# A change to a kernel

A Trainium2 kernel in raw Bass. Each change is traced through the code before it is run; then its result is given, and at the end why.

## The inputs

From the reference program:

~~~python
kernel_name = 'mk_prb_d1_jaxref_r2_1632b0'
~~~

The reference program's inputs, by name, type and shape:

~~~text
L0_attn_x: float32 [8, 1024, 512]
L0_attn_wq: float32 [512, 16, 32]
L0_attn_wk: float32 [512, 16, 32]
L0_attn_wv: float32 [512, 16, 32]
L0_attn_wo: float32 [512, 512]
L0_attn_omega: float32 [128, 32]
L0_attn_ln1_g: float32 [512]
L0_attn_ln1_b: float32 [512]
L0_attn_w1: float32 [512, 2048]
L0_attn_b1: float32 [2048]
L0_attn_w2: float32 [2048, 512]
L0_attn_b2: float32 [512]
L0_attn_ln2_g: float32 [512]
L0_attn_ln2_b: float32 [512]
L0_ffn_W_r: float32 [512, 512]
L0_ffn_W_k: float32 [512, 512]
L0_ffn_W_v: float32 [512, 512]
L0_ffn_mu_r: float32 [512]
L0_ffn_mu_k: float32 [512]
~~~

## The kernel

This version passes the check below. Parts that the changes do not touch are left out, as marked.

~~~python
import concourse.bass as bass
from concourse import mybir
from collections import namedtuple
from contextlib import ExitStack, nullcontext
FP32 = mybir.dt.float32
FP32R = mybir.dt.float32r
ALU = mybir.AluOpType
ACT = mybir.ActivationFunctionType
AX = mybir.AxisListType
P = 128
D = 512
H = 16
KD = D // H
M = 128
FF = 2048
NC = D // P
HC = P // KD
FC = FF // P
KW = KD + 2
TG = 2
GT = TG * P
W = D
# ... lines 23 to 29 stand in the diff
          ("act_k21", 2048), ("qT", 4096), ("qT_lo", 4096), ("ka_hi", 4096), ("ka_lo", 4096), ("gate", 4096),
          ("squares", 2048), ("pick", 2048), ("o", 4096), ("xb", 4096), ("y", 4096), ("omegaT", 512),
# ... lines 32 to 38 stand in the diff
            ("t3_4_lo", 1024), ("t3_5_hi", 1024), ("t3_5_lo", 1024), ("t3_6_hi", 1024), ("t3_6_lo", 1024),
            ("t3_7_lo", 1024), ("hs", 2048))
# ... lines 41 to 57 left out
KEYS_OVER = (("wk_hi", "wk_hi", 0), ("wk_lo", "wk_lo", 0), ("wq_hi", "wr_hi", 0), ("wq_lo", "wr_lo", 0),
             ("wv_hi", "wv_hi", 0), ("wv_lo", "wv_lo", 0), ("xT0_hi", "wo_hi", 0), ("xT0_lo", "wo_hi", 4096),
             ("xT1_hi", "wo_lo", 0), ("xT1_lo", "wo_lo", 4096), ("xin", "gate", 0), ("xn", "xb", 0),
# ... lines 61 to 67 stand in the diff
SHARED = (("wk_hi", (P, NC, D), FP32R), ("wk_lo", (P, NC, D), FP32R), ("wr_hi", (P, NC, D), FP32R),
          ("wr_lo", (P, NC, D), FP32R), ("wv_hi", (P, NC, D), FP32R), ("wv_lo", (P, NC, D), FP32R),
# ... lines 70 to 82 left out
class Scope:
    def __init__(self, nc, name, places=None, shared=()):
        self.nc, self.name, self.places, self.shared, self.sems = nc, name, places, shared, []
    def sbuf_tensor(self, name, shape, dt):
        if name in self.shared:
            return nullcontext(self.shared[name])
        if self.places is None:
            return self.nc.sbuf_tensor(self.name + name, shape, dt)
        return nullcontext(self.nc.alloc_sbuf_tensor_at(self.name + name, shape, dt, offset=self.places[name]))
    def psum_tensor(self, name, shape, dt):
        return self.nc.psum_tensor(self.name + name, shape, dt)
    def sem(self, name):
        self.sems.append(self.nc.alloc_semaphore(self.name + name))
        return self.sems[-1]
# ... lines 97 to 102 left out
def lay_out(at, *tensors):
    places = {}
    for name, size in tensors:
        places[name] = at
# ... lines 107 to 109 left out
def tile_of(cols, t):
    return cols.rearrange("p (n t) -> p t n", t=TG)[:, t]
def load_turned(sp, dst, src, loaded):
    for b in range(HC):
        sp.dma_start(dst[b * KD:(b + 1) * KD, :, :].rearrange("p c (a n) -> p c a n", a=HC),
                     src.rearrange("(a i) (c b) n -> b i c a n", a=HC, b=HC)[b]).then_inc(loaded, 16)
class Bank:
    def __init__(self, mem, ctx, name):
        self.t = ctx.enter_context(mem.psum_tensor(name, [P, W], FP32))
        self.full = mem.sem(name + "_full")
        self.free = mem.sem(name + "_free")
BankAt = namedtuple("BankAt", "t")
class Pair:
    def __init__(self, mem, ctx, name, shape):
        self.hi = ctx.enter_context(mem.sbuf_tensor(name + "_hi", shape, FP32R))
        self.lo = ctx.enter_context(mem.sbuf_tensor(name + "_lo", shape, FP32R))
    def __getitem__(self, key):
        return (self.hi[key], self.lo[key])
def f32(ap):
    return ap.bitcast(FP32)
def wait(eng, sem, value):
    if isinstance(value, int) and value <= 0:
        return
    eng.wait_ge(sem, value)
def wait_alone(eng, sem, value, passed):
    wait(eng, sem, value)
    eng.sem_inc(passed, 1)
def product(pe, out, stationary, moving, start, stop):
    for n, (a, b) in enumerate(TERMS):
        last = pe.matmul(out, stationary[a], moving[b], start=start and n == 0,
                         stop=stop and n == len(TERMS) - 1)
    return last
def halves(bank):
    return bank.t[:, :].rearrange("p (a n) -> p a n", a=2)
def by_half(bank):
    return bank[:, :].rearrange("p (a n) -> p a n", a=2)
def by_head(bank):
# ... lines 147 to 152 stand in the diff
    pool.memset(ident[:, :], 0.0).then_inc(made, 1)
    pool.wait_ge(made, 1)
    pool.affine_select(out=ident[:, :], in_=ident[:, :], compare_op=ALU.not_equal, fill=1.0, base=0,
                       pattern=[[-1, P]], channel_multiplier=1).then_inc(made, 1)
def split_weights(mem, ctx, name, weights, stages, banks=(), ident=None):
# ... lines 158 to 174 left out
    def load(sp, part=every):
# ... lines 176 to 180 left out
    def turn(pe, part=every):
# ... lines 182 to 191 left out
    def hi(act, part=every):
# ... lines 193 to 200 left out
    def lo(dve, part=every):
# ... lines 202 to 207 left out
class Norm:
    def __init__(self, mem, ctx, name, eps):
        def sb(n, shape):
            return ctx.enter_context(mem.sbuf_tensor(f"{name}_{n}", shape, FP32))
# ... lines 212 to 214 left out
        self.base = sb("base", [P, TG])
# ... lines 216 to 281 left out
def keys_pass(nc, places, shared, early, wo, w_r, w_k, w_v, mu_r, mu_k, x, wq, wk, wv, omega, xn_d, xT_d, u_d, kv_d, n_batches, groups_per_batch):
    G = n_batches * groups_per_batch
    GB = groups_per_batch
    x_g, xn_g = by_group(x), by_group(xn_d)
    mem = Scope(nc, "keys_", places, {name: shared[name] for name in ("omegaT", "ident", "sq_all")})
    ctx = ExitStack()
    with ctx:
        def sb(name, shape, dt=FP32):
            return ctx.enter_context(mem.sbuf_tensor(name, shape, dt))
        def sem(name):
            return mem.sem(name)
        w = {n: Pair(mem, ctx, "w" + n, [P, NC, D]) for n in "qkv"}
        omT = sb("omegaT", [P, M])
        ident = sb("ident", [P, P])
# ... lines 296 to 324 left out
        turn = ctx.enter_context(mem.psum_tensor("turn", [P, W], FP32))
        turn_halves = turn[:, :].rearrange("p (a n) -> p a n", a=2)
        feat = [Bank(mem, ctx, f"feat{j}") for j in range(HC)]
        k_bank, q_bank, v_bank = (ring[1], ring[0]), (ring[2], ring[1]), (ring[2], ring[1])
        sp_passed, pool_passed = sem("sp_passed"), sem("pool_passed")
# ... lines 330 to 664 left out
        def _(pe):
# ... lines 666 to 669 left out
            def do(job, n, g, b, i):
# ... lines 671 to 691 left out
                if job in ("q", "k", "v"):
# ... lines 693 to 695 left out
                    if job == "k":
                        bank, full = k_bank[n], k_full[n]
# ... lines 698 to 703 left out
                    if job == "q":
                        bank, full = q_bank[n], q_full[n]
# ... lines 706 to 709 left out
                    if job == "v":
                        bank, full = v_bank[n], v_full[n]
# ... lines 712 to 782 left out
            last_groups(do, do_next, PE_KEYS_END)
# ... lines 784 to 796 stand in the diff
        def sb(name, shape, dt=FP32):
            return ctx.enter_context(mem.sbuf_tensor(name, shape, dt))
        def sem(name):
            return mem.sem(name)
        w = {n: Pair(mem, ctx, "w" + n, [P, NC, D]) for n in ("k", "r", "v", "o")}
        omT = sb("omegaT", [P, M])
        ident = sb("ident", [P, P])
        mask = sb("mask", [P, NC])
        pick = sb("pick", [P, NC, M], FP32R)
        gain, offset = sb("gain", [P, D]), sb("offset", [P, D])
        mu = sb("mu", [P, 2, NC])
# ... lines 808 to 813 stand in the diff
        mixed = sb("mixed", [P, NC, GT])
        mix = [Pair(mem, ctx, f"mix{n}", [P, NC, GT]) for n in range(2)]
# ... lines 816 to 820 left out
        below_parts = sb("below_parts", [P, TG, HC, 2, H], FP32R)
        belowT = sb("belowT", [P, GT], FP32R)
        pT = [sb(f"pT{j}_hi", [P, 2 * GT]) for j in range(HC)]
        kvz = sb("kvz_hi", [P, NC, HC, 2 * KD])
        kv_in = sb("kv_in", [P, NC, HC, KW])
# ... lines 826 to 829 left out
        oT = Pair(mem, ctx, "oT", [P, NC, GT])
        norm = Norm(mem, ctx, "n1", EPS1)
        part = sb("part", [P, 4, D // 2])
        part_out = [sb("part_out", [P, 3, 2, D // 2], FP32R), sb("part_last", [P, 1, 2, D // 2], FP32R)]
        turn = ctx.enter_context(mem.psum_tensor("turn", [P, W], FP32))
        feat = [Bank(mem, ctx, f"feat{j}") for j in range(HC)]
        num = Bank(mem, ctx, "num")
        gated = [Bank(mem, ctx, f"gated{t}") for t in range(TG)]
        sp_passed = sem("sp_passed")
        mask_made, pick_ready = sem("mask_made"), sem("pick_ready")
        consts_loaded = sem("consts_loaded")
        q_loaded, x_loaded, xb_loaded = (early.q_loaded, sem("q_loaded1")), early.x_loaded, sem("xb_loaded")
# ... lines 842 to 845 left out
        act_k2_ready, ka_hi, ka_ready = sem("act_k2_ready"), sem("ka_hi"), sem("ka_ready")
        k_full, k_free = [sem(f"k_full{n}") for n in range(2)], [sem(f"k_free{n}") for n in range(2)]
        r_full, r_free = [sem(f"r_full{n}") for n in range(2)], [sem(f"r_free{n}") for n in range(2)]
        out_full, out_free = [sem(f"out_full{n}") for n in range(2)], [sem(f"out_free{n}") for n in range(2)]
        wo_full, wo_free = [sem(f"wo_full{n}") for n in range(2)], [sem(f"wo_free{n}") for n in range(2)]
        r_stored = sem("r_stored")
# ... lines 852 to 856 left out
        oT_hi, oT_ready = sem("oT_hi"), sem("oT_ready")
# ... lines 858 to 869 stand in the diff
                    ("r", 0, 0), ("exp", 0, 0), ("mix", 0, 1), ("r", 1, 0), ("oT", 0, -1),
                    ("num", 0, 0), ("exp", 1, 0), ("num", 1, 0), ("mix", 1, 1), ("num", 2, 0),
                   ("part_hi", 0, 0)]
        POOL_BODY = [("diff", 0, 1), ("k", 0, 0), ("k", 1, 0), ("norm", 0, -2), ("mix", 0, 1), ("oT", 0, -1),
# ... lines 874 to 880 stand in the diff
        OF_BATCH = {"kv": 0, "part_load": 0, "part_sums": 0, "part_hi": 1, "part_lo": 2, "part_store": 3}
# ... lines 882 to 893 left out
        def load_kv(sp, b):
            sp.dma_start(kv_in[:, :, :, :].rearrange("p c j k -> p (c j k)"), kv_d[b]).then_inc(kv_loaded, 16)
        def sync(sp):
# ... lines 897 to 900 left out
            def do(job, n, g, b, i):
# ... lines 902 to 928 left out
                if job == "rden_store":
                    wait_alone(sp, rden_ready, g + 1, sp_passed)
                    sp.dma_start(rden_d[g].rearrange("j c (q n) -> (j c q) n", n=2 * KD // 2), rden[:, :])\
                        .then_inc(rden_stored, 16)
                if job == "rep_load":
                    wait_alone(sp, rden_stored, 16 * g + 16, sp_passed)
# ... lines 935 to 939 left out
                if job == "xb":
                    wait(sp, wo_free[0], g)
                    if not (isinstance(g, int) and g == 0):
                        wait_alone(sp, wo_free[1], g, sp_passed)
                    sp.dma_start(xb[:, :, :], xn_g[g]).then_inc(xb_loaded, 16)
                if job == "store_r":
                    for t in range(TG):
                        sp.wait_ge(out_free[t], g + 1)
                    sp.dma_start(r_g[g], gate[:, :, :]).then_inc(r_stored, 16)
# ... lines 949 to 954 stand in the diff
            pool.memset(mask[:, :], 0.0).then_inc(mask_made, 1)
            norm.init(pool)
            for k, at in enumerate(j * (KD + 1) + s * H for j in range(HC) for s in range(2)):
# ... lines 958 to 1061 left out
        def vector(dve):
            def do(job, n, g, b, i):
# ... lines 1064 to 1095 left out
                if job == "exp" and n == 0 or job == "hi":
                    for j in range(HC):
                        dve.wait_ge(e_ready[j], 2 * g + n + 1)
                        wait(dve, num.full, NC * g + 2 * n)
                        dve.tensor_scalar(pT[j][:, :], feat[j].t[:, :], FLOOR, None, ALU.add).then_inc(feat[j].free, 1)
# ... lines 1101 to 1107 left out
                if job == "out":
                    dve.wait_ge(out_full[n], g + 1)
                    dve.scalar_tensor_tensor(out=gate[:, n, :], in0=gate[:, n, :], scalar=1.0, in1=gated[n].t[:, :],
                                             op0=ALU.add, op1=ALU.mult).then_inc(out_free[n], 1)
                if job == "wo":
                    dve.wait_ge(wo_full[n], g + 1)
# ... lines 1114 to 1121 stand in the diff
                    wait(dve, norm.ready, g)
                    norm.reduce(dve, g, [y[:, t, :] for t in range(TG)])
# ... lines 1124 to 1130 left out
        def tensor(pe):
            def rows(j):
                return slice(j * KD, (j + 1) * KD)
            def do(job, n, g, b, i):
                if job == "max":
                    pe.wait_ge(q_loaded[g % 2], 64 * (g // 2) + 64)
                    for c in range(NC):
                        for j in range(HC):
                            if c == 0:
                                wait(pe, feat[j].free, 4 * g + n)
# ... lines 1141 to 1152 left out
                if job == "feat":
                    for c in range(2):
# ... lines 1155 to 1163 left out
                        for j in range(HC):
                            last = pe.matmul(feat[j].t[:, cols], pick[rows(j), 2 * n + c, :], belowT[rows(j), :],
                                             start=False, stop=True)
                            if c == 1:
                                last.then_inc(feat[j].full, 1)
                if job == "num":
                    if n == 0:
                        pe.wait_ge(kvz_ready, 2 * b + 2)
                    wait(pe, num.free, NC * g + n)
                    for j in range(HC):
                        pe.wait_ge(feat[j].free, 4 * g + 3 + n // 2)
                    for part in range(2):
                        for j in range(HC):
                            last = pe.matmul(num.t[rows(j), part * GT:(part + 1) * GT],
                                             kvz[:, n, j, part * KD:(part + 1) * KD],
                                             pT[j][:, n % 2 * GT:(n % 2 + 1) * GT], start=True, stop=True)
                    last.then_inc(num.full, 1)
                if job == "wo":
# ... lines 1182 to 1188 stand in the diff
                    pe.wait_ge(mix_ready, 2 * g + 1)
                    wait(pe, out_free[n], g)
                    wait(pe, wo_free[n], g - 1)
# ... lines 1192 to 1204 left out
                if job == "out":
                    pe.wait_ge(ka_ready, 2 * g + 2)
                    pe.wait_ge(r_free[n], g + 1)
                    for c in range(NC):
                        last = product(pe, gated[n].t[:, :], ka[:, c, n * P:(n + 1) * P], w["v"][:, c, :],
                                       start=c == 0, stop=c == NC - 1)
                    last.then_inc(out_full[n], 1)
            run(pe, do, PE_BODY)
# ... lines 1213 to 1221 stand in the diff
    HB = 4
    NQ = 3
    Q = D // 2
    mem = Scope(nc, "ffn_", places)
    ctx = ExitStack()
    with ctx:
        def sb(name, shape, dt=FP32):
            return ctx.enter_context(mem.sbuf_tensor(name, shape, dt))
        def sem(name):
            return mem.sem(name)
        wa = [Pair(mem, ctx, f"wa{n}", [P, NC, 2 * P]) for n in range(NH)]
        wb = [Pair(mem, ctx, f"wb{n}", [P, 2, D]) for n in range(NH)]
        t3 = [Pair(mem, ctx, f"t3_{n}", [P, Q]) for n in range(NH)]
        tq = [sb(f"tq{n}", [P, 2, 2, Q], FP32R) for n in range(NQ)]
# ... lines 1236 to 1241 stand in the diff
        r_in = sb("r_in", [P, TG, D])
        yT = Pair(mem, ctx, "yT", [P, NC, GT])
# ... lines 1244 to 1246 left out
        ht = [Pair(mem, ctx, f"ht{n}", [P, 7, P]) for n in range(2)]
        norm = Norm(mem, ctx, "n2", EPS1)
# ... lines 1249 to 1259 stand in the diff
        raw_hi, raw_lo, s_made, s_hi, s_lo = sem("raw_hi"), sem("raw_lo"), sem("s_made"), sem("s_hi"), sem("s_lo")
        part_loaded = [sem(f"part_loaded{n}") for n in range(2)]
# ... lines 1262 to 1264 left out
        sum_ready, normed, gained, offsets = sem("sum_ready"), sem("normed"), sem("gained"), sem("offsets")
# ... lines 1266 to 1276 left out
        loaded = [sem(f"w3_loaded{n}") for n in range(len(stages))]
# ... lines 1278 to 1284 stand in the diff
                    ("w1", 7, 0), ("hs", 7, 0), ("w1", 0, 1), ("hs", 0, 1)]
        DVE_BODY = [("w1", 1, 0), ("hs", 1, 0), ("stats", 0, -1), ("w1", 2, 0), ("hs", 2, 0), ("w1", 3, 0), ("hs", 3, 0),
                    ("final", 0, -1), ("yb", 0, 0), ("w1", 4, 0), ("hs", 4, 0), ("w1", 5, 0), ("hs", 5, 0), ("base", 0, 0),
                    ("w1", 6, 0), ("hs", 6, 0),
# ... lines 1289 to 1295 stand in the diff
            for g in range(1, G):
# ... lines 1297 to 1303 left out
        def room(n):
            return ((left.k_full, G), (left.r_full, G), (left.r_full, G), (left.out_full, G), (left.num_full, NC * G),
# ... lines 1306 to 1316 stand in the diff
                        sp.wait_ge(left.mix_ready, 2 * G)
                        sp.wait_ge(left.carried, G + 1)
                        sp.wait_ge(left.part_stored, 32 * NH)
# ... lines 1320 to 1322 left out
                    if n == 0:
                        for dst, src in ((bias2[:, :], row_on_all(b2, D)), (gain[:, :], row_on_all(ln2_g, D)),
                                         (offset[:, :], row_on_all(ln2_b, D)),
                                         (bias1[:, :], b1.rearrange("(c p) -> p c", p=P))):
# ... lines 1327 to 1332 stand in the diff
                        for t in range(TG):
                            sp.wait_ge(result[t].full, 1)
                    for dst, at, a in ((wb[n].hi[:, 0, Q:D], 0, 0), (wb[n].lo[:, 0, Q:D], 0, 1),
                                       (t3[n].hi[:, :], 1, 0), (t3[n].lo[:, :], 1, 1)):
                        sp.dma_start(f32(dst), part_d[n][:, at, a, :]).then_inc(part_loaded[n // HB], 16)
                if job == "t":
                    k = step(g, n)
# ... lines 1340 to 1353 stand in the diff
                        sp.wait_ge(w_split, len(pieces))
                    sp.dma_start(x_in[:, :, :], x_g[g]).then_inc(xr_loaded, 16)
                    sp.dma_start(r_in[:, :, :], r_g[g]).then_inc(xr_loaded, 16)
# ... lines 1357 to 1367 left out
        def gpsimd(pool):
            norm.init(pool)
            def do(job, n, g):
                if job == "base" and g == 0:
                    pool.wait_ge(consts_loaded, 16 * 4)
                    pool.wait_ge(left.feat_full[HC - 1], 4 * G)
# ... lines 1374 to 1392 left out
        def scalar(act):
            def do(job, n, g):
                if job == "weights":
                    act.wait_ge(*room(n))
                    if n == NH - 1:
                        act.wait_ge(left.o_ready, G)
                    for k in (2 * n, 2 * n + 1):
                        act.wait_ge(loaded[k % ns], 16 * (k // ns + 1))
                        act.activation(pieces[k][1][0], stage(k), ACT.Copy).then_inc(rounded, 1)
                if job == "turn":
                    if g == 0:
                        for j in range(HC):
                            act.wait_ge(left.feat_full[j], 4 * G)
                    elif g == 1:
                        for m in range(HB):
                            act.wait_ge(hidden[m].full, NH // HB)
# ... lines 1409 to 1417 stand in the diff
                        act.wait_ge(consts_loaded, 16 * 4)
                    act.wait_ge(bank.full, n // HB + 1)
# ... lines 1420 to 1424 left out
                    last.then_inc(bank.free, 1)
                    act.wait_ge(bank.free, n // HB + 1)
                    if n < HB:
                        act.wait_ge(left.out_full, G)
                        act.wait_ge(left.ka_ready, 2 * G)
                        if n == HB - 1:
                            act.wait_ge(left.r_stored, 16 * G)
                    else:
                        act.wait_ge(used[n % HB], n // HB)
                    act.activation(hT[n % HB].hi[:, :, :], hid[n % 2][:, :, :], ACT.Copy).then_inc(h_hi[n % 2], 1)
# ... lines 1435 to 1455 left out
                if job == "hs":
                    k = step(g, n)
                    act.wait_ge(s_made, 4 * k + 4)
                    act.activation(ht[n % 2].hi[:, 3:7, :], hs[:, :, :], ACT.Copy).then_inc(s_hi, 1)
# ... lines 1460 to 1468 left out
        def vector(dve):
            def do(job, n, g):
                if job == "weights":
                    for k in (2 * n, 2 * n + 1):
                        dve.wait_ge(rounded, k + 1)
                        dve.tensor_tensor(pieces[k][1][1], stage(k), f32(pieces[k][1][0]), ALU.subtract)\
                            .then_inc(w_split, 1)
# ... lines 1476 to 1483 stand in the diff
                                      ALU.subtract).then_inc(h_ready[n % HB], 1)
                elif job == "w1":
# ... lines 1486 to 1489 left out
                    dve.wait_ge(hidden[n % 2].free, bank_use(g, n) + 1)
# ... lines 1491 to 1493 left out
                    dve.tensor_tensor(s3, a11, a21, ALU.subtract).then_inc(s_made, 1)
                    dve.wait_ge(s_made, 4 * k + 1)
                    dve.tensor_tensor(s2, s1, a11, ALU.subtract).then_inc(s_made, 1)
# ... lines 1497 to 1528 left out
                if job == "end":
# ... lines 1530 to 1534 left out
                    else:
                        m = [bank[:, a * Q:(a + 1) * Q] for bank in sums for a in range(2)]
                        part = yb[:, :, :].rearrange("p t (a n) -> p (t a) n", a=2)
# ... lines 1538 to 1559 left out
                if job == "stats" and g == G - 1:
                    dve.wait_ge(offsets, G)
                    for t in range(TG):
                        dve.wait_ge(normed, TG * g + t + 1)
                        dve.tensor_tensor(yb[:, t, :], yb[:, t, :], gain[:, :], ALU.mult).then_inc(gained, 1)
                        dve.wait_ge(gained, g + 1 + t)
                        dve.tensor_tensor(x_in[:, t, :], yb[:, t, :], x_in[:, t, :], ALU.add).then_inc(done, 1)
            def rest():
                run(dve, do, DVE_BODY, (("w1", 0, 1), ("hs", 0, 1)))
                do("stats", 0, G - 1)
# ... lines 1570 to 1592 stand in the diff
                            pe.wait_ge(left.feat_free[n], 4 * G)
                    wait(pe, bank.free, bank_use(g, n))
# ... lines 1595 to 1598 left out
                    last.then_inc(bank.full, 1)
                if job == "w2" and g == 0:
                    pe.wait_ge(h_ready[n % HB], n // HB + 1)
                    pe.wait_ge(w_split, 2 * n + 2)
                    for t in range(TG):
                        if n == 0:
                            pe.wait_ge(left.belowT_ready, G)
                            pe.wait_ge(left.num_free, NC * G)
# ... lines 1607 to 1609 left out
                        if n == NH - 1:
                            last.then_inc(result[t].full, 1)
                    if n < NH - HB:
                        last.then_inc(used[n % HB], 1)
                elif job == "w2":
# ... lines 1615 to 1622 left out
                    for m, (q, right) in enumerate(((2, b11), (0, b21), (1, t4), (3, t1), (4, t3[n][:, :]), (5, t2), (6, b22))):
                        if n == 0 and g == 1 and m in (2, 4):
                            pe.wait_ge(hidden[m // 2 + 1].free, NH // HB)
# ... lines 1626 to 1641 left out
        return Programs(sync, gpsimd, scalar, vector, tensor, mem), y_loaded, stored
PE_CROSSING = (("attend", "max", 0, -1), ("attend", "num", 3, -2), ("attend", "k", 0, -1), ("attend", "max", 1, -1),
# ... lines 1644 to 1664 stand in the diff
                ("attend", "num", 0, -1), ("attend", "oT", 0, -2), ("attend", "exp", 1, -1), ("attend", "num", 1, -1), ("ffn", "weights", 0, 0), ("attend", "num", 2, -1),
                ("attend", "num", 3, -1), ("ffn", "turn", 0, 0), ("ffn", "weights", 1, 0), ("ffn", "weights", 2, 0),
                ("attend", "norm", 0, -2), ("ffn", "w1", 0, 0), ("ffn", "w1", 1, 0), ("ffn", "weights", 3, 0),
# ... lines 1668 to 1670 left out
                ("ffn", "turn", 0, 1))
POOL_CROSSING = (("attend", "norm", 0, -3), ("attend", "k", 0, -1), ("attend", "k", 1, -1), ("attend", "oT", 0, -2),
                 ("attend", "stats", 0, -2), ("attend", "norm", 0, -2), ("attend", "oT", 0, -1),
# ... lines 1674 to 1685 stand in the diff
def performer_and_gated_block(nc, x, wq, wk, wv, wo, omega, ln1_g, ln1_b, w1, b1, w2, b2, ln2_g, ln2_b,
                              w_r, w_k, w_v, mu_r, mu_k, out):
    B, S, _ = x.shape
    n_groups = B * S // GT
    rows = [B * S, D]
    x_rows = x.rearrange("b s d -> (b s) d")
    out_rows = out.rearrange("b s d -> (b s) d")
    xn_d = nc.dram_tensor("xn_d", rows, FP32, kind="Internal").ap()
# ... lines 1694 to 1699 stand in the diff
    keys_places, _ = lay_out(alone, *KEYS_LATE)
    ffn_places, late = lay_out(alone, *FFN_ALONE)
    places.update(lay_out(late, *ATTEND_LATE)[0])
# ... lines 1703 to 1707 left out
    early = Early(scope, *[scope.sem(name) for name in Early._fields[1:]])
    shared = {name: nc.alloc_sbuf_tensor_at("shared_" + name, list(shape), dt, offset=places[name])
              for name, shape, dt in SHARED}
    keys_pass(nc, keys_places, shared, early, wo, w_r, w_k, w_v, mu_r, mu_k, x_rows, wq, wk, wv, omega, xn_d, xT_d, u_d, kv_d,
              B, S // GT)
# ... lines 1713 to 1724 stand in the diff
                attend_do(job, n, n_groups + g, B - 1, S // GT + g)
            else:
                ffn_do(job, n, g)
    with nc.Block() as block:
        @block.sync
        def _(sp):
# ... lines 1731 to 1733 left out
            sp.wait_ge(y_loaded, 16 * n_groups)
            sp.wait_ge(stored, 16 * n_groups + 16)
# ... lines 1736 to 1778 left out
~~~

## The check

Each version is built for the chip and then run in the instruction-level simulator with its race detector on. The run must end, and the outputs must be finite and agree with the reference within bounds. A version can fail by a data race, a semaphore race, a deadlock, NaN or inf, wrong values, a read of memory that it has not written, or a refusal by the build. The simulator fills memory that was never written with NaN and refuses most reads of bytes that still belong to an earlier tile.

## Change 1, to the kernel above

~~~diff
--- before.py
+++ after.py
@@ -23,7 +23,8 @@
 KB = 1024
 SBUF_START, SBUF_END = 16512, 229344
 ATTEND = (("wk_hi", 8192), ("wk_lo", 8192), ("wr_hi", 8192), ("wr_lo", 8192), ("mix0_hi", 4096), ("mix0_lo", 4096),
-          ("mix1_hi", 4096), ("mix1_lo", 4096), ("wv_hi", 8192), ("wv_lo", 8192), ("kvz_hi", 8192), ("kvz_lo", 8192),
+          ("mix1_hi", 4096), ("mix1_lo", 4096), ("wv_hi", 8192), ("wv_lo", 8192), ("kvz_hi", 8192), ("kv_in", 2176), ("belowT", 1024),
+          ("below_parts", 1024), ("kvz_spare", 3968),
           ("pT0_hi", 2048), ("pT0_lo", 2048), ("pT1_hi", 2048), ("pT1_lo", 2048), ("pT2_hi", 2048), ("pT3_hi", 2048),
           ("sq_all", 4096), ("wo_hi", 8192), ("wo_lo", 8192), ("raw", 8192), ("oT_hi", 4096),
           ("oT_lo", 4096), ("diff", 4096), ("mixed", 4096), ("xTf", 4128), ("uq", 4096), ("act_k20", 2048),
@@ -32,7 +33,7 @@
           ("omegaT_lo", 512), ("ident", 512), ("mu", 32))
 ATTEND_LATE = (("sq", 128), ("top", 128), ("below", 128), ("den", 128), ("rden", 128), ("mask", 32), ("n1_stats", 64),
                ("n1_mv", 32), ("n1_base", 32), ("n1_negmean", 32), ("n1_power", 32), ("n1_rstd", 32), ("n1_shift", 32),
-               ("gain", 2048), ("offset", 2048), ("kv_in", 2176), ("belowT", 1024), ("below_parts", 1024))
+               ("gain", 2048), ("offset", 2048), ("y_turned", 4096))
 FFN_ALONE = (("hid0", 2048), ("hid1", 2048), ("bias2", 2048), ("gain2", 2048), ("offset2", 2048), ("bias1", 64),
              ("n2_stats", 64), ("n2_base", 32), ("n2_negmean", 32), ("n2_power", 32), ("n2_rstd", 32), ("n2_shift", 32))
 FFN_LATE = (("t3_2_lo", 1024), ("t3_3_hi", 1024), ("t3_3_lo", 1024), ("t3_4_hi", 1024),
@@ -61,7 +62,7 @@
              ("xT_whole", "y", 0), ("uq", "diff", 0), ("uk", "mixed", 0), ("squares0", "xTf", 0),
              ("squares1", "xTf", 2048), ("v_parts0", "uq", 0), ("v_parts1", "ka_hi", 0), ("kT", "qT", 0),
              ("uq_turned", "o", 0), ("q_squares0", "act_k20", 0), ("q_squares1", "act_k21", 0),
-             ("e0", "kvz_hi", 0), ("e1", "kvz_lo", 0), ("pk0", "pT0_hi", 0),
+             ("e0", "kvz_hi", 0), ("e1", "kvz_hi", 8192), ("pk0", "pT0_hi", 0),
              ("pk1", "raw", 0), ("kv_sum0", "mix1_hi", 0),
              ("kv_sum1", "squares", 0), ("omegaT", "omegaT", 0),
              ("ident", "ident", 0))
@@ -147,6 +148,8 @@
     return bank[:, :].rearrange("p (h k) -> p h k", h=H)
 def by_group(dram):
     return dram.rearrange("(g t p) d -> g p t d", t=TG, p=P)
+def by_pairs(dram):
+    return dram.rearrange("(g p t) d -> g p t d", t=TG, p=P)
 def row_on_all(vector, n):
     return vector.rearrange("(a n) -> a n", a=1).broadcast_to([P, n])
 def make_identity(pool, ident, made):
@@ -784,13 +787,13 @@
     end_of(nc, mem)
 AttendLeft = namedtuple("AttendLeft", "mix_full mix_ready carried k_full r_full out_full out_free wo_full wo_free num_full "
                         "num_free o_ready belowT_ready feat_full feat_free ka_ready "
-                        "r_stored y_stored part_stored")
-def attend_pass(nc, places, shared, early, ln1_g, ln1_b, w2, xn_d, xT_d, u_d, kv_d, y_d, r_d,
+                        "r_stored y_stored yT_stored part_stored")
+def attend_pass(nc, places, shared, early, ln1_g, ln1_b, w2, xn_d, xT_d, u_d, kv_d, y_d, yT_d, r_d,
                 den_d, rden_d, part_d, n_batches, groups_per_batch):
     G = n_batches * groups_per_batch
     GB = groups_per_batch
     S = GB * GT
-    xn_g, y_g, r_g = by_group(xn_d), by_group(y_d), by_group(r_d)
+    xn_g, y_g, r_g = by_pairs(xn_d), by_pairs(y_d), by_group(r_d)
     mem = Scope(nc, "attend_", places, shared)
     ctx = ExitStack()
     with ctx:
@@ -808,6 +811,7 @@
         sq_all = sb("sq_all", [P, 32, TG, H])
         xb = sb("xb", [P, TG, D])
         y = sb("y", [P, TG, D])
+        y_turned = sb("y_turned", [P, H, KD, TG])
         qT = [sb(name, [P, NC, GT]) for name in ("qT", "uq")]
         xT = sb("xTf", [P, NC, 1 + GT])
         diff = sb("diff", [P, NC, GT])
@@ -858,12 +862,13 @@
         part_loaded, part_made, part_hi = sem("part_loaded"), sem("part_made"), sem("part_hi")
         part_ready, part_stored = sem("part_ready"), sem("part_stored")
         y_ready, gained, offsets, y_stored = sem("y_ready"), sem("gained"), sem("offsets"), sem("y_stored")
+        y_turns, yT_stored = sem("y_turns"), sem("yT_stored")
         PE_BODY = [("max", 0, 0), ("num", 3, -1), ("k", 0, 0), ("max", 1, 0), ("k", 1, 0), ("r", 0, 0),
                    ("below", 0, 0), ("feat", 0, 0), ("r", 1, 0), ("out", 0, 0), ("feat", 1, 0),
                    ("num", 0, 0), ("out", 1, 0), ("num", 1, 0), ("wo", 0, -1), ("wo", 1, -1),
                    ("num", 2, 0)]
         DVE_BODY = [("top", 0, 0), ("top", 1, 0), ("recip", 0, -1), ("below", 0, 0), ("mix", 0, 1), ("exp", 0, 0), ("o", 0, -1), ("out", 0, 0),
-                    ("out", 1, 0), ("mix", 1, 1), ("hi", 1, 0), ("wo", 0, -1), ("wo", 1, -1),
+                    ("out", 1, 0), ("mix", 1, 1), ("hi", 1, 0), ("turn_y", 0, -2), ("wo", 0, -1), ("wo", 1, -1),
                     ("stats", 0, -1),
                    ("part_lo", 0, 0)]
         ACT_BODY = [("num", 3, -1), ("norm", 0, -2), ("k", 0, 0), ("k", 1, 0), ("below", 0, 0), ("kv", 0, 0),
@@ -874,7 +879,7 @@
                      ("stats", 0, -1), ("mix", 1, 1),
                    ("part_sums", 0, 0)]
         SP_BODY = [("load_x", 0, 1), ("q", 0, 1), ("den_store", 0, -1), ("den_load", 0, -1), ("rden_store", 0, -1),
-                   ("rep_load", 0, -1), ("store_y", 0, -2), ("xb", 0, -1), ("store_r", 0, 0),
+                   ("rep_load", 0, -1), ("store_y", 0, -2), ("xb", 0, -1), ("store_r", 0, 0), ("store_yT", 0, -2),
                    ("kv", 0, 0),
                    ("part_load", 0, 0), ("part_store", 0, 0)]
         HEAD = [("mix", 1)]
@@ -949,6 +954,9 @@
                 if job == "store_y":
                     sp.wait_ge(offsets, TG * g + TG)
                     sp.dma_start(y_g[g], y[:, :, :]).then_inc(y_stored, 16)
+                if job == "store_yT":
+                    wait_alone(sp, y_turns, TG * g + TG, sp_passed)
+                    sp.dma_start(yT_d[g], y_turned[:, :, :, :].rearrange("p b j t -> p b (j t)")).then_inc(yT_stored, 16)
             run(sp, do, SP_BODY)
             return do
         def gpsimd(pool):
@@ -1114,8 +1122,14 @@
                     if n == 0:
                         dve.wait_ge(xb_loaded, 16 * g + 16)
                         wait(dve, y_stored, 16 * g)
+                    wait(dve, y_turns, TG * (g - 1) + n + 1)
                     dve.tensor_tensor(y[:, n, :], gated[n].t[:, :], xb[:, n, :], ALU.add)\
                         .then_inc(wo_free[n], 1)
+                if job == "turn_y":
+                    wait(dve, yT_stored, 16 * g)
+                    for t in range(TG):
+                        dve.wait_ge(offsets, TG * g + t + 1)
+                        dve.transpose(y_turned[:, :, :, t], y[:, t, :].rearrange("p (b k) -> p b k", k=KD)).then_inc(y_turns, 1)
                 if job == "stats":
                     for t in range(TG):
                         dve.wait_ge(wo_free[t], g + 1)
@@ -1182,7 +1196,7 @@
                     pe.wait_ge(oT_ready, g + 1)
                     pe.wait_ge(out_free[n], min(g + 2, G) if isinstance(g, int) else g + 2)
                     for c in range(NC):
-                        last = product(pe, gated[n].t[:, :], oT[:, c, n * P:(n + 1) * P], w["o"][:, c, :],
+                        last = product(pe, gated[n].t[:, :], [tile_of(part, n) for part in oT[:, c, :]], w["o"][:, c, :],
                                        start=c == 0, stop=c == NC - 1)
                     last.then_inc(wo_full[n], 1)
                 if job == "k":
@@ -1213,9 +1227,9 @@
             return do
         left = AttendLeft(mix_full, mix_ready, carried, k_full[1], r_full[1], out_full[1], out_free, wo_full[1], wo_free,
                           num.full, num.free, o_ready, belowT_ready,
-                          [f.full for f in feat], [f.free for f in feat], ka_ready, r_stored, y_stored, part_stored)
+                          [f.full for f in feat], [f.free for f in feat], ka_ready, r_stored, y_stored, yT_stored, part_stored)
         return Programs(sync, gpsimd, scalar, vector, tensor, mem), left, ident
-def feed_forward_pass(nc, places, left, ident, x, w1, b1, w2, b2, ln2_g, ln2_b, y_d, r_d, part_d, out, n_groups):
+def feed_forward_pass(nc, places, left, ident, x, w1, b1, w2, b2, ln2_g, ln2_b, y_d, yT_d, r_d, part_d, out, n_groups):
     G = n_groups
     x_g, y_g, r_g, out_g = by_group(x), by_group(y_d), by_group(r_d), by_group(out)
     NH = FC // 2
@@ -1236,6 +1250,7 @@
         bias1 = sb("bias1", [P, FC])
         bias2, gain, offset = sb("bias2", [P, D]), sb("gain2", [P, D]), sb("offset2", [P, D])
         y = sb("y_in", [P, TG, D])
+        y_flat = y[:, :, :].rearrange("p t d -> p (t d)").rearrange("p (c n) -> p c n", c=NC)
         yb = sb("yb", [P, TG, D])
         s = sb("s", [P, TG, D])
         x_in = sb("x_in", [P, TG, D])
@@ -1249,11 +1264,11 @@
         result = [Bank(mem, ctx, "result0")]
         hidden = [Bank(mem, ctx, f"hidden{n}") for n in range(HB)]
         result.append(Bank(mem, ctx, "result1"))
-        turn = [Bank(mem, ctx, f"turn{n}") for n in range(2)]
         sums = [result[0].t, hidden[2].t, hidden[3].t, result[1].t]
         sp_passed = sem("sp_passed")
         consts_loaded = sem("consts_loaded")
         y_loaded, xr_loaded, yT_hi, yb_ready = sem("y_loaded"), sem("xr_loaded"), sem("yT_hi"), sem("yb_ready")
+        yT_loaded, yT_ready = sem("yT_loaded"), sem("yT_ready")
         h_hi = [sem(f"h_hi{n}") for n in range(2)]
         h_ready = [sem(f"h_ready{n}") for n in range(HB)]
         used = [sem(f"used{n}") for n in range(HB)]
@@ -1278,7 +1293,7 @@
         rounded, w_split = sem("w3_rounded"), sem("w3_split")
         ns = len(stages)
         PE_BODY = [("w1", 1, 0), ("w1", 2, 0), ("w2", 0, 0), ("w1", 3, 0), ("w2", 1, 0), ("w1", 4, 0), ("w2", 2, 0),
-                   ("w1", 5, 0), ("w2", 3, 0), ("w1", 6, 0), ("w2", 4, 0), ("turn", 0, 1), ("w1", 7, 0), ("w2", 5, 0),
+                   ("w1", 5, 0), ("w2", 3, 0), ("w1", 6, 0), ("w2", 4, 0), ("w1", 7, 0), ("w2", 5, 0),
                    ("w2", 6, 0), ("w1", 0, 1), ("w2", 7, 0)]
         ACT_BODY = [("w1", 1, 0), ("hs", 1, 0), ("w1", 2, 0), ("end", 0, -1), ("hs", 2, 0), ("w1", 3, 0), ("hs", 3, 0),
                     ("w1", 4, 0), ("hs", 4, 0), ("w1", 5, 0), ("hs", 5, 0), ("w1", 6, 0), ("hs", 6, 0), ("turn", 0, 1),
@@ -1289,7 +1304,7 @@
                     ("turn", 0, 1), ("w1", 7, 0), ("hs", 7, 0), ("w1", 0, 1), ("hs", 0, 1), ("end", 0, 0)]
         POOL_BODY = [("end", 0, 0)]
         SP_BODY = [("t", 2, 0), ("t", 3, 0), ("t", 4, 0), ("end", 0, -1), ("base", 0, 0), ("t", 5, 0), ("t", 6, 0),
-                   ("t", 7, 0), ("t", 0, 1), ("t", 1, 1)]
+                   ("t", 7, 0), ("y", 0, 1), ("t", 0, 1), ("t", 1, 1)]
         def run(eng, do, order, head=()):
             for job, n, g in head:
                 do(job, n, g)
@@ -1306,11 +1321,14 @@
                     (left.num_full, NC * G), (left.wo_full, G), (left.wo_full, G))[n]
         def sync(sp):
             def do(job, n, g):
-                if job == "y" and g == 0:
+                if job == "yT" and g == 0:
                     for j in range(HC):
                         sp.wait_ge(left.feat_full[j], 4 * G)
-                    sp.wait_ge(left.y_stored, 16)
-                    sp.dma_start(y[:, :, :], y_g[0]).then_inc(y_loaded, 16)
+                    sp.wait_ge(left.yT_stored, 16)
+                    load_turned(sp, y_flat, yT_d[0], yT_loaded)
+                if job == "y":
+                    wait_alone(sp, yT_ready, 2 * g + 2, sp_passed)
+                    sp.dma_start(y[:, :, :], y_g[g]).then_inc(y_loaded, 16)
                 if job == "weights":
                     if n == 0:
                         sp.wait_ge(left.mix_full, 2 * G)
@@ -1327,6 +1345,8 @@
                             with nc.allow_non_contiguous_dma(reason="one vector of the layer's width"):
                                 sp.dma_start(dst, src).then_inc(consts_loaded, 16)
                 if job == "part":
+                    if n == 0:
+                        sp.wait_ge(left.yT_stored, 16 * G)
                     if n < NH - HB:
                         sp.wait_ge(used[n], 1)
                     else:
@@ -1340,14 +1360,13 @@
                     wait_alone(sp, w2_done, k - NQ + 1, sp_passed)
                     sp.dma_start(f32(tq[k % NQ][:, :, :, :]), part_d[n][:, 2:4, :, :]).then_inc(tq_loaded[k % NQ], 16)
                 if job == "base":
-                    for m in range(2):
-                        sp.wait_ge(turn[m].full, g + 1)
                     wait_alone(sp, yb_ready, g + 1, sp_passed)
                     if g == 0:
                         sp.wait_ge(left.y_stored, 16 * G)
+                        sp.wait_ge(left.yT_stored, 16 * G)
                         sp.wait_ge(left.r_stored, 16 * G)
                     if g < G - 1:
-                        sp.dma_start(y[:, :, :], y_g[g + 1]).then_inc(y_loaded, 16)
+                        load_turned(sp, y_flat, yT_d[g + 1], yT_loaded)
                     wait_alone(sp, base_ready, g, sp_passed)
                     wait(sp, stored, 16 * g)
                     if g == 0:
@@ -1409,9 +1428,9 @@
                     else:
                         for m in range(2):
                             act.wait_ge(hidden[m].full, bank_use(g, m))
+                    act.wait_ge(yT_loaded, 64 * g + 64)
                     for m in range(2):
-                        act.wait_ge(turn[m].full, g + 1)
-                        act.activation(yT.hi[:, 2 * m:2 * m + 2, :], halves(turn[m]), ACT.Copy).then_inc(yT_hi, 1)
+                        act.activation(yT.hi[:, 2 * m:2 * m + 2, :], y_flat[:, 2 * m:2 * m + 2, :], ACT.Copy).then_inc(yT_hi, 1)
                 if job == "w1" and g == 0:
                     bank = hidden[n % HB]
                     if n == 0:
@@ -1476,8 +1495,8 @@
                 if job == "turn":
                     for m in range(2):
                         dve.wait_ge(yT_hi, 2 * g + m + 1)
-                        dve.tensor_tensor(yT.lo[:, 2 * m:2 * m + 2, :], halves(turn[m]),
-                                          f32(yT.hi[:, 2 * m:2 * m + 2, :]), ALU.subtract).then_inc(turn[m].free, 1)
+                        dve.tensor_tensor(yT.lo[:, 2 * m:2 * m + 2, :], y_flat[:, 2 * m:2 * m + 2, :],
+                                          f32(yT.hi[:, 2 * m:2 * m + 2, :]), ALU.subtract).then_inc(yT_ready, 1)
                 if job == "w1" and g == 0:
                     dve.wait_ge(h_hi[n % 2], n // 2 + 1)
                     dve.tensor_tensor(hT[n % HB].lo[:, :, :], hid[n % 2][:, :, :], f32(hT[n % HB].hi[:, :, :]),
@@ -1570,23 +1589,10 @@
             return do, rest
         def tensor(pe):
             def do(job, n, g):
-                if job == "turn":
-                    pe.wait_ge(y_loaded, 16 * g + 16)
-                    for m in range(2):
-                        wait(pe, turn[m].free, g)
-                        if g < 2:
-                            pe.wait_ge(left.wo_free[m], G - 1 + g)
-                            pe.wait_ge(left.out_free[m], G)
-                        for c in range(2):
-                            for t in range(TG):
-                                last = pe.transpose(turn[m].t[:, c * GT + t * P:c * GT + (t + 1) * P],
-                                                    y[:, t, (2 * m + c) * P:(2 * m + c + 1) * P], ident[:, :])
-                        last.then_inc(turn[m].full, 1)
                 if job == "w1":
                     bank = hidden[n % HB] if g == 0 else hidden[n % 2]
                     if n == 0:
-                        for m in range(2):
-                            pe.wait_ge(turn[m].free, g + 1)
+                        pe.wait_ge(yT_ready, 2 * g + 2)
                     if g == 0:
                         pe.wait_ge(w_split, 2 * n + 1)
                         if n < HB:
@@ -1644,21 +1650,21 @@
                ("attend", "k", 1, -1), ("attend", "r", 0, -1), ("attend", "below", 0, -1), ("attend", "feat", 0, -1),
                ("attend", "r", 1, -1), ("attend", "out", 0, -1), ("attend", "num", 0, -1), ("attend", "out", 1, -1),
                ("attend", "feat", 1, -1), ("attend", "num", 1, -1), ("attend", "wo", 0, -2), ("attend", "num", 2, -1),
-               ("attend", "wo", 1, -2), ("attend", "num", 3, -1), ("ffn", "turn", 0, 0), ("ffn", "w1", 0, 0),
+               ("attend", "wo", 1, -2), ("attend", "num", 3, -1), ("ffn", "w1", 0, 0),
                ("ffn", "w1", 1, 0), ("ffn", "w1", 2, 0), ("ffn", "w2", 0, 0), ("ffn", "w2", 1, 0),
                ("ffn", "w1", 3, 0), ("attend", "wo", 0, -1), ("attend", "wo", 1, -1), ("ffn", "w1", 4, 0),
                ("ffn", "w2", 2, 0), ("ffn", "w2", 3, 0), ("ffn", "w1", 5, 0), ("ffn", "w2", 4, 0),
-               ("ffn", "w1", 6, 0), ("ffn", "w1", 7, 0), ("ffn", "w2", 5, 0), ("ffn", "turn", 0, 1),
+               ("ffn", "w1", 6, 0), ("ffn", "w1", 7, 0), ("ffn", "w2", 5, 0),
                ("ffn", "w2", 6, 0), ("ffn", "w2", 7, 0))
 DVE_CROSSING = (("attend", "top", 0, -1), ("attend", "top", 1, -1), ("attend", "recip", 0, -2),
                 ("attend", "below", 0, -1), ("attend", "exp", 0, -1), ("attend", "o", 0, -2),
-                ("attend", "out", 0, -1), ("attend", "out", 1, -1), ("attend", "hi", 1, -1), ("attend", "wo", 0, -2),
+                ("attend", "out", 0, -1), ("attend", "out", 1, -1), ("attend", "hi", 1, -1), ("attend", "turn_y", 0, -3), ("attend", "wo", 0, -2),
                 ("ffn", "weights", 0, 0), ("attend", "wo", 1, -2), ("attend", "stats", 0, -2), ("ffn", "turn", 0, 0),
                 ("ffn", "weights", 1, 0), ("attend", "recip", 0, -1), ("ffn", "weights", 2, 0), ("ffn", "w1", 0, 0),
                 ("ffn", "w1", 1, 0), ("attend", "o", 0, -1), ("ffn", "weights", 3, 0), ("ffn", "weights", 4, 0),
-                ("attend", "wo", 0, -1), ("ffn", "w1", 2, 0), ("attend", "wo", 1, -1), ("ffn", "w1", 3, 0),
+                ("attend", "turn_y", 0, -2), ("attend", "wo", 0, -1), ("ffn", "w1", 2, 0), ("attend", "wo", 1, -1), ("ffn", "w1", 3, 0),
                 ("attend", "stats", 0, -1), ("ffn", "weights", 5, 0), ("ffn", "w1", 4, 0), ("ffn", "weights", 6, 0),
-                ("ffn", "weights", 7, 0), ("ffn", "w1", 5, 0), ("ffn", "w1", 6, 0), ("ffn", "w1", 7, 0),
+                ("ffn", "weights", 7, 0), ("ffn", "w1", 5, 0), ("ffn", "w1", 6, 0), ("attend", "turn_y", 0, -1), ("ffn", "w1", 7, 0),
                 ("ffn", "base", 0, 0), ("ffn", "turn", 0, 1), ("ffn", "end", 0, 0))
 ACT_CROSSING = (("attend", "num", 3, -2), ("attend", "norm", 0, -3), ("attend", "k", 0, -1), ("attend", "k", 1, -1),
                 ("attend", "r", 0, -1), ("attend", "below", 0, -1), ("attend", "exp", 0, -1), ("attend", "r", 1, -1),
@@ -1674,12 +1680,12 @@
                  ("ffn", "base", 0, 0), ("attend", "stats", 0, -1), ("attend", "norm", 0, -1), ("ffn", "end", 0, 0))
 SP_CROSSING = (("attend", "part_store", 0, -1), ("attend", "den_store", 0, -2), ("attend", "xb", 0, -2), ("attend", "den_load", 0, -2),
                ("attend", "rden_store", 0, -2), ("attend", "rep_load", 0, -2), ("ffn", "weights", 0, 0),
-               ("attend", "store_y", 0, -3), ("attend", "store_r", 0, -1), ("ffn", "y", 0, 0),
-               ("ffn", "weights", 1, 0), ("attend", "den_store", 0, -1), ("ffn", "weights", 2, 0),
+               ("attend", "store_y", 0, -3), ("attend", "store_r", 0, -1), ("attend", "store_yT", 0, -3), ("ffn", "yT", 0, 0),
+               ("ffn", "weights", 1, 0), ("ffn", "y", 0, 0), ("attend", "den_store", 0, -1), ("ffn", "weights", 2, 0),
                ("attend", "den_load", 0, -1), ("attend", "xb", 0, -1), ("attend", "rden_store", 0, -1),
                ("ffn", "weights", 3, 0), ("attend", "rep_load", 0, -1), ("ffn", "weights", 4, 0),
-               ("attend", "store_y", 0, -2), ("ffn", "weights", 5, 0), ("ffn", "weights", 6, 0),
-               ("ffn", "weights", 7, 0), ("attend", "store_y", 0, -1), ("ffn", "base", 0, 0),
+               ("attend", "store_y", 0, -2), ("attend", "store_yT", 0, -2), ("ffn", "weights", 5, 0), ("ffn", "weights", 6, 0),
+               ("ffn", "weights", 7, 0), ("attend", "store_y", 0, -1), ("attend", "store_yT", 0, -1), ("ffn", "base", 0, 0),
                ("ffn", "part", 0, 0), ("ffn", "part", 1, 0), ("ffn", "part", 2, 0), ("ffn", "part", 3, 0),
                ("ffn", "t", 0, 1), ("ffn", "t", 1, 1), ("ffn", "part", 4, 0), ("ffn", "part", 5, 0),
                ("ffn", "part", 6, 0), ("ffn", "part", 7, 0))
@@ -1694,6 +1700,7 @@
     xT_d = nc.dram_tensor("xT_d", [n_groups, P, NC, GT], FP32, kind="Internal").ap()
     u_d = nc.dram_tensor("u_d", [n_groups, P, H, KD * TG], FP32, kind="Internal").ap()
     y_d = nc.dram_tensor("y_d", rows, FP32, kind="Internal").ap()
+    yT_d = nc.dram_tensor("yT_d", [n_groups, P, H, KD * TG], FP32, kind="Internal").ap()
     r_d = nc.dram_tensor("r_d", rows, FP32, kind="Internal").ap()
     kv_d = nc.dram_tensor("kv_d", [B, P, H * KW], FP32, kind="Internal").ap()
     places, alone = lay_out(SBUF_START, *ATTEND)
@@ -1713,12 +1720,12 @@
     den_d = nc.dram_tensor("den_d", [n_groups, HC, NC, GT], FP32, kind="Internal").ap()
     rden_d = nc.dram_tensor("rden_d", [n_groups, HC, NC, GT], FP32, kind="Internal").ap()
     part_d = nc.dram_tensor("part_d", [FC // 2, P, 4, 2, D // 2], FP32, kind="Internal").ap()
-    attend, left, ident = attend_pass(nc, places, shared, early, ln1_g, ln1_b, w2, xn_d, xT_d, u_d, kv_d, y_d, r_d, den_d,
+    attend, left, ident = attend_pass(nc, places, shared, early, ln1_g, ln1_b, w2, xn_d, xT_d, u_d, kv_d, y_d, yT_d, r_d, den_d,
                                       rden_d, part_d, B, S // GT)
     for name, over, at in FFN_OVER:
         ffn_places[name] = places[over] + at
     ffn, y_loaded, stored = feed_forward_pass(
-        nc, ffn_places, left, ident, x_rows, w1, b1, w2, b2, ln2_g, ln2_b, y_d, r_d, part_d, out_rows, n_groups)
+        nc, ffn_places, left, ident, x_rows, w1, b1, w2, b2, ln2_g, ln2_b, y_d, yT_d, r_d, part_d, out_rows, n_groups)
     def crossing(eng, attend_do, ffn_do, order):
         for where, job, n, g in order:
             if where == "attend":
~~~

### Trace

1. Hunks in order.
- ATTEND: `kvz_lo` (8192) becomes `kv_in` 2176, `belowT` 1024, `below_parts` 1024, `kvz_spare` 3968.
- ATTEND_LATE: those three leave and `y_turned` 4096 enters.
- KEYS_OVER: `e1` is named as `kvz_hi` + 8192.
- New `by_pairs`; `xn_g` and `y_g` of the attend pass use it.
- New tensor `y_turned`, semaphores `y_turns` and `yT_stored`, jobs `turn_y` (DVE) and `store_yT` (SP), DRAM tensor `yT_d`.
- `wo` takes its stationary columns through `tile_of`.
- FFN: PE job `turn` and its two PSUM banks go. `yT` (SP, group 0) and `base` load transposed y into `y_flat`. The `y` job now loads plain y for any group. New semaphores `yT_loaded`, `yT_ready`. ACT and DVE `turn` read `y_flat`. `part` and `base` wait on `yT_stored`.
- Body and crossing lists are reordered to match.

2. Space. 2176 + 1024 + 1024 + 3968 = 8192, so everything behind in ATTEND keeps its address, and `kvz_hi` + 8192 is the old place of `kvz_lo`. The late list loses 4224 and gains 4096, a net fall of 128 bytes. The moved buffers now lie under the keys pass's `e1`; that pass closes with `end_of(nc, mem)`, whose body is left out. FFN_OVER is left out too, so its neighbours there cannot be checked.

3. Does the row order agree? With pairs, y partition p, tile t holds row 2p+t of the group. `tile_of(part, n)` takes columns n, n+2, ... of `oT`, which are those same rows. `xb` is loaded by the same pattern and `y_d` is stored by it, so DRAM stays in plain row order and the FFN's `by_group` read still matches. `oT[:, c, :]` yields (hi, lo), the list keeps that order, and `product` indexes it by `a`. Consistent.

4. Is the transpose right? The Vector engine page says DVE transposes independent 32×32 blocks. So `y_turned[32a+k, b, i, t]` = y row 32a+i, tile t, column 32b+k, which is token 64a+2i+t. `load_turned` sends head index 4c+b, partition i, block a to `dst[32b+i, c, a, n]`. The feature is then 128c+32b+i and the token 64a+n. That is the old `yT` layout. `y_flat` is [128, 4, 256], and four DMAs give 64 per group, which fits `64 * g + 64`.

5. Is `y` overwritten in attend before `turn_y` reads it? `wait(dve, y_turns, TG * (g - 1) + n + 1)`: for g=0 the values are -1 and 0, both skipped. For g=1 they are 1 and 2, and for the last group 2G-3 and 2G-2. Each is the turn of the same tile of the previous group, listed earlier on DVE (`turn_y -3` before `wo -2`, `turn_y -2` before `wo -1`). `y_turned` itself is held by `wait(dve, yT_stored, 16 * g)`. No gap here.

6. Can `turn_y` or `store_yT` block in a ring? In body g, `turn_y(g-2)` needs `store_yT(g-3)`, issued in SP's body g-1 behind `store_r(g-1)`, which needs only DVE `out(g-1)`. The offsets it waits for were already needed by the following `wo`, through `y_stored`. The last one sits after `w1 6`; part of the ACT crossing is left out, so that wait is followed only on the printed engines, where no ring appears.

7. FFN group 0. SP `yT` waits `yT_stored` 16 and issues four loads. ACT turns at `yT_loaded` 64, and DVE raises `yT_ready` to 2. SP `("ffn", "y", 0, 0)` passes `2 * 0 + 2` and loads y(0), so `y_loaded` is 16. Did the removed `y_stored` 16 matter? DVE passed `wait(dve, y_stored, 16 * g)` for `wo` of group G-2 before its `turn 0`, so the store of group 0 is ordered when G is at least 3, as the -3 entries imply.

8. FFN group 1: who loads plain y(1)? Before the change, `base` with g=0 did: `sp.dma_start(y[:, :, :], y_g[g + 1]).then_inc(y_loaded, 16)`. Now that line is `load_turned(sp, y_flat, yT_d[g + 1], yT_loaded)`, which neither loads plain y nor raises `y_loaded`. The only remaining increment of `y_loaded` is in the job `y`.

9. Enumerating calls of `y` with g=1. SP_CROSSING is printed whole in the diff. Its FFN entries are `weights`, `yT 0`, `y 0 0`, `base 0 0`, `part 0..3`, `t 0 1`, `t 1 1`, `part 4..7`. There is no `("ffn", "y", 0, 1)`. SP_BODY contains `("y", 0, 1)`, and the loop is `for g in range(1, G)`, so its first trip, g=1, asks for y(2).

10. Could a head list supply it? `run` takes `head`, and SP's call lies in left-out lines 1357 to 1367, which the diff does not alter. Before the change, job `y` acted only with `g == 0` and `base` loaded the rest, so an unaltered head entry for group 1 would have had no work to do. Nothing printed supplies y(1).

11. Following the counts. After the crossing `y_loaded` is 16. In body trip g=1, SP runs `t 2`, `t 3`, `t 4`, `end`, then `base(1)`, which executes `wait_alone(sp, yb_ready, g + 1, sp_passed)`, that is `yb_ready` ≥ 2. DVE_BODY has `("yb", 0, 0)`, which consumes plain y of group 1; its wait line is left out. If it waits for 32, it stops at once: the next increment, y(2), stands in SP order behind this `base(1)`. SP waits for `yb_ready`, DVE for `y_loaded`, and neither moves.

12. Does a closing line settle it without the unseen wait? The program's end has `sp.wait_ge(y_loaded, 16 * n_groups)`. Valid loads are y(0) and y(2) to y(G-1): G-1 loads, 16G-16. If the list were not clipped at G, y(G) would itself wait for `yT_ready` ≥ 2G+2, while only G turns of 2 ever occur. Either way the run cannot end.

13. Remaining places. `yT_ready` ≥ 2 replaces both `turn[m].free` waits before `w1 0`, and DVE raises it to 2 only after both halves. The removed `turn[m].full` waits in `base` go with PE's reads of y, which are gone too. The plain y load over `y_flat` follows `yT_ready`, which follows ACT's `yT_hi`.

14. Weighing. Layout, transpose and write-after-read orders hold on the printed lines; the left-out overlays remain an open but lesser risk. The missing load of y for group 1 holds on every schedule: the count of `y_loaded` falls 16 short, and SP and DVE should stand still at the first steady FFN trip. The forecast is a hang.

Verdict before the run: it deadlocks (chance of passing: 8 in 100).

### Result

The version deadlocked.

~~~text
DeadlockException: Deadlock detected!
simulate(): machine quiescent with 41 timeline(s) still parked — deadlock:
  core 0 I-16305: parked on SemWait { wait: SyncWait { sync_type: semaphore, id: 203, ant_name: Some("ffn_yb_ready"), wait_mode: sem_ge_imm, wait_value: Some(2), wait_reg: None }, receive_overhead_ns: 0 }
  core 0 I-18495: parked on SemWait { wait: SyncWait { sync_type: semaphore, id: 182, ant_name: Some("ffn_n2_chain"), wait_mode: sem_ge_imm, wait_value: Some(12), wait_reg: None }, receive_overhead_ns: 8 }
  core 0 I-21326: parked on SemWait { wait: SyncWait { sync_type: semaphore, id: 218, ant_name: Some("ffn_s_made"), wait_mode: sem_ge_imm, wait_value: Some(20), wait_reg: None }, receive_overhead_ns: 8 }
  core 0 I-27343: parked on SemWait { wait: SyncWait { sync_type: semaphore, id: 200, ant_name: Some("ffn_y_loaded"), wait_mode: sem_ge_imm, wait_value: Some(32), wait_reg: None }, receive_overhead_ns: 11 }
  core 0 I-41495: parked on SemWait { wait: SyncWait { sync_type: semaphore, id: 217, ant_name: Some("ffn_raw_lo"), wait_mode: sem_ge_imm, wait_value: Some(5), wait_reg: None }, receive_overhead_ns: 29 }
[cut]
~~~

## Trying a fix

Steps 8 to 12 found it: no call loads plain y of group 1. "ffn_y_loaded" parked at 32 is the unfed second load; "ffn_yb_ready" parked at 2 is SP in base(1). SP_CROSSING must issue y(1) after base(0), before its group-1 "t" jobs, as SP_BODY does.

~~~diff
--- before.py
+++ after.py
@@ -1688,5 +1688,5 @@
                ("ffn", "weights", 7, 0), ("attend", "store_y", 0, -1), ("attend", "store_yT", 0, -1), ("ffn", "base", 0, 0),
                ("ffn", "part", 0, 0), ("ffn", "part", 1, 0), ("ffn", "part", 2, 0), ("ffn", "part", 3, 0),
-               ("ffn", "t", 0, 1), ("ffn", "t", 1, 1), ("ffn", "part", 4, 0), ("ffn", "part", 5, 0),
+               ("ffn", "y", 0, 1), ("ffn", "t", 0, 1), ("ffn", "t", 1, 1), ("ffn", "part", 4, 0), ("ffn", "part", 5, 0),
                ("ffn", "part", 6, 0), ("ffn", "part", 7, 0))
 def performer_and_gated_block(nc, x, wq, wk, wv, wo, omega, ln1_g, ln1_b, w1, b1, w2, b2, ln2_g, ln2_b,
~~~

The new call waits for yT_ready 4, which DVE's turn of group 1 supplies from base(0)'s turned load, so y_flat has been read before plain y covers it. y_loaded then reaches 32 and, with y(2) onward, 16G, if the left-out loop clips y(G). No printed wait of that turn needs a later SP job. Left-out overlays and steady-loop races, which the deadlock may have hidden, are the remaining risk. Chance of passing: 82 in 100.

The patched version passed the check.

The pass confirms that y(1) was the missing load; the patched version was not run on a chip. The patch cures the fault and gives up no part of the change. "must issue y(1) after base(0), before its group-1 "t" jobs" is too strong in its second half: the printed waits of `t` and `part` need nothing that follows from y(1), so by those lines the end of SP_CROSSING would serve too. How the loop clips y(G) rests on left-out lines.

## Why change 1 failed

A wait for a count ends only if instructions already issued or that can still be reached supply it. Before the change, `base` kept this rule for plain y: `sp.dma_start(y[:, :, :], y_g[g + 1]).then_inc(y_loaded, 16)` loaded each next group in the crossing and the loop alike. By the code a chip would hang too, as no instruction that can still be reached supplies the missing increment (not run).

The trace in hindsight. The forecast of a hang was right. Steps 8 and 9 decided it. Step 11 put the left-out wait of `yb` as a condition, and the message bears it out. Step 10 rested on the unseen call of `run` for SP; the one added entry shows that no head entry supplied the load. Step 12's count holds. The pass of the patched version, which keeps the pair layout, the block transpose and the moved buffers, settles for the simulator the doubts left open in steps 2 and 6.

To carry over. When a load that ran one group ahead inside another job becomes a job of its own, list the group of every call across the crossing list and the first loop trip, and check that each group is loaded exactly once.
